# A change to a kernel

A Trainium2 kernel in raw Bass. Each change is traced through the code before it is run; then its result is given, and at the end why.

## The inputs

From the reference program:

~~~python
kernel_name = 'mk_adaln_d1_jaxref_r8_1b7f66'
_drawn_inputs = setup_inputs
def setup_inputs(seed: int=0):
    np.random.seed(seed)
    _w = jnp.asarray
    def _L0_attn_setup():
        import jax, jax.numpy as jnp
        import numpy as np
        B, T, C = (2, 256, 128)
        DIM, H = (128, 16)
        HD = DIM // H
        key = jax.random.key(seed)
        ks = jax.random.split(key, 6)
        s_in = 1.0 / np.sqrt(C)
        s_proj = 1.0 / np.sqrt(DIM)
        return {'x': jax.random.normal(ks[0], (B, T, C), dtype=jnp.float32), 'Wqkv': jax.random.normal(ks[1], (C, 3 * DIM), dtype=jnp.float32) * s_in, 'bqkv': jnp.zeros((3 * DIM,), dtype=jnp.float32), 'r_sigma': jnp.float32(0.1), 'Wproj': jax.random.normal(ks[2], (DIM, C), dtype=jnp.float32) * s_proj, 'bproj': jnp.zeros((C,), dtype=jnp.float32)}
    _L0_attn_in = _L0_attn_setup()
    def _L0_ffn_setup():
        import jax, jax.numpy as jnp
        import numpy as np
        B, T, D_IN, D_OUT = (4, 256, 128, 128)
        N_EXPERTS, N_ACTIVE = (8, 2)
        key = jax.random.key(seed)
        k1, k2, k3, k4, k5 = jax.random.split(key, 5)
        s_in = 1.0 / np.sqrt(D_IN)
        x = jax.random.normal(k1, (B, T, D_IN), dtype=jnp.float32)
        w_router = jax.random.uniform(k2, (N_EXPERTS, D_IN), jnp.float32, -s_in, s_in)
        b_router = jax.random.uniform(k3, (N_EXPERTS,), jnp.float32, -s_in, s_in)
        w_experts = jax.random.uniform(k4, (N_EXPERTS, D_OUT, D_IN), jnp.float32, -s_in, s_in)
        b_experts = jax.random.uniform(k5, (N_EXPERTS, D_OUT), jnp.float32, -s_in, s_in)
        return {'x': x, 'w_router': w_router, 'b_router': b_router, 'w_experts': w_experts, 'b_experts': b_experts}
    _L0_ffn_in = _L0_ffn_setup()
    _L0_c = _w((lambda *s: np.random.randn(*s).astype(np.float32) * 0.05)(16, 128))
    _L0_wmod = _w((lambda *s: np.random.randn(*s).astype(np.float32) * 0.05)(128, 6 * 128) * 128 ** (-0.5))
    _d = {'L0_attn_x': _L0_attn_in['x'], 'L0_attn_Wqkv': _L0_attn_in['Wqkv'], 'L0_attn_bqkv': _L0_attn_in['bqkv'], 'L0_attn_r_sigma': _L0_attn_in['r_sigma'], 'L0_attn_Wproj': _L0_attn_in['Wproj'], 'L0_attn_bproj': _L0_attn_in['bproj'], 'L0_ffn_w_router': _L0_ffn_in['w_router'], 'L0_ffn_b_router': _L0_ffn_in['b_router'], 'L0_ffn_w_experts': _L0_ffn_in['w_experts'], 'L0_ffn_b_experts': _L0_ffn_in['b_experts'], 'L0_c': _L0_c, 'L0_wmod': _L0_wmod}
    _x0 = _d['L0_attn_x']
    _d['L0_attn_x'] = jax.random.normal(jax.random.fold_in(jax.random.key(seed), 1), (16, 256, 128), dtype=_x0.dtype)
    del _x0
    return _d
def setup_inputs(seed=0):
    import zlib
    import numpy as np
    out = dict(_drawn_inputs(seed))
    spreads = {'L0_attn_bqkv': (0.0, 0.1), 'L0_attn_bproj': (0.0, 0.614)}
    factors = {'L0_ffn_b_experts': 8.0}
    for name, (base, spread) in spreads.items():
        noise = np.random.default_rng([zlib.crc32(name.encode()), seed]).standard_normal(out[name].shape)
        drawn = base * np.exp(spread * noise) if base else spread * noise
        out[name] = jnp.asarray(drawn.astype(out[name].dtype))
    for name, factor in factors.items():
        out[name] = (out[name] * factor).astype(out[name].dtype)
    return out
~~~

## The kernel

This version passes the check below. Parts that the changes do not touch are left out, as marked.

~~~python
from contextlib import ExitStack
import concourse.bass as bass
from concourse import mybir
F32 = mybir.dt.float32
F32R = mybir.dt.float32r
U32 = mybir.dt.uint32
ALU = mybir.AluOpType
ACT = mybir.ActivationFunctionType
AX = mybir.AxisListType
LN_EPS = 1e-5
GATE_MIN = 0.25
def adaln_block(nc, x, w_qkv, b_qkv, sigma, w_proj, b_proj, w_router, b_router, w_experts, b_experts, cond, w_mod, out):
    NB, T, C = x.shape
    P = 128
    NT = T // P
    NE = w_router.shape[0]
    HD = 8
    H = C // HD
    R = 4
    G = H // R
    ROWS = P // R
    VH = 40
    NC = 4
    EC = NE // NC
    STEPS = NE * NT
    HE = NE // 2
    WIDE = NB - 3
    NQKV = 3 * C
    NN = 2 * R * 2 * G
    xv = x.rearrange("b (p t) c -> b p (t c)", t=NT)
    ov = out.rearrange("b (p t) c -> b p (t c)", t=NT)
    rb_dram = nc.dram_tensor("rb_rows", [NB, 3 * C], F32).ap()
    with ExitStack() as ctx:
        def sb(name, shape, dt=F32):
            return ctx.enter_context(nc.sbuf_tensor(name, shape, dt))
        def sem(name):
            return ctx.enter_context(nc.semaphore(name))
        scores = ctx.enter_context(nc.psum_tensor("scores", [P, R, NT * T], F32))
        att_ps = ctx.enter_context(nc.psum_tensor("att_ps", [P, 512], F32))
        ffn_ps = ctx.enter_context(nc.psum_tensor("ffn_ps", [P, 512], F32))
        mid_ps = ctx.enter_context(nc.psum_tensor("mid_ps", [P, 512], F32))
        qkv_ps = ctx.enter_context(nc.psum_tensor("qkv_ps", [P, 512], F32))
        x_all = sb("x_all", [P, NB, NT * C])
        rb_all = sb("rb_all", [P, NB, 3 * C])
# ... lines 45 to 47 left out
        wqk_sb = sb("wqk_sb", [P, 2, C])
# ... lines 49 to 68 left out
        scale_col = sb("scale_col", [P, 2, NB])
        shift_col = sb("shift_col", [P, 2, NB])
# ... lines 71 to 79 left out
        nw_pick = sb("nw_pick", [P, R, G])
        nw = sb("nw", [P, R, 2, G])
        stats = sb("stats", [P, 2, 2, 6])
# ... lines 83 to 89 stand in the diff
        norm_hi = sb("norm_hi", [P, T], F32R)
        norm_parts = sb("norm_parts", [P, T], F32R)
        st = sb("st", [P, 2, G, 2 * T], F32R)
        vpad = sb("vpad", [P, 2, NT, H, VH])
# ... lines 94 to 103 left out
        eq = sb("eq", [P, NT, 2, NE])
        mask = sb("mask", [P, 2, NT, 2, NE], F32R)
# ... lines 106 to 111 stand in the diff
        ld_gate = sem("ld_gate")
        ld_x = sem("ld_x")
        ld_x0 = sem("ld_x0")
        ld_x1 = sem("ld_x1")
        ld_xb = (sem("ld_xb0"), sem("ld_xb1"))
# ... lines 117 to 126 left out
        ld_rb = (sem("ld_rb0"), sem("ld_rb1"))
        st_in = (sem("st_in0"), sem("st_in1"))
        stored = sem("stored")
# ... lines 130 to 137 left out
        vpad1_ok = sem("vpad1_ok")
# ... lines 139 to 146 left out
        mod_sb = sem("mod_sb")
# ... lines 148 to 159 left out
        wet_sb = sem("wet_sb")
        wr_sb_ok = sem("wr_sb_ok")
        bn1 = sem("bn1")
        ve1 = sem("ve1")
        rstd1 = sem("rstd1")
        xn_ok = sem("xn_ok")
        xt_ps = sem("xt_ps")
        h1_ok = sem("h1_ok")
        qk_ps = sem("qk_ps")
        qkf_ok = sem("qkf_ok")
        hi_ok = sem("hi_ok")
        lo_ok = sem("lo_ok")
        sq_ok = sem("sq_ok")
        n_ps = sem("n_ps")
        nh_ok = sem("nh_ok")
        norm_ok = sem("norm_ok")
        v_ps = sem("v_ps")
        v_ok = sem("v_ok")
        qk_a = sem("qk_a")
        qk_b = sem("qk_b")
# ... lines 180 to 186 left out
        x1_ok = sem("x1_ok")
# ... lines 188 to 191 left out
        x2t_ps = sem("x2t_ps")
        h2_ok = sem("h2_ok")
# ... lines 194 to 198 left out
        logit_ok = sem("logit_ok")
# ... lines 200 to 204 left out
        m_sb = sem("m_sb")
        b_ps = sem("b_ps")
# ... lines 207 to 212 stand in the diff
        res_ok = sem("res_ok")
        prod_ok = sem("prod_ok")
# ... lines 215 to 217 left out
        last_ok = sem("last_ok")
        def has(b):
# ... lines 220 to 226 stand in the diff
                return (qkv_ps[:, :], scores[:, 0, :], scores[:, 1, :], scores[:, 3, :])[c]
            return (ffn_ps[:, :], att_ps[:, :], qkv_ps[:, :], scores[:, 1, :])[c]
# ... lines 229 to 235 stand in the diff
            if b < WIDE:
                return mid_ps[:, T:T + NT * C]
            return mid_ps[:, 0:NT * C] if b < NB - 1 else scores[:, 2, 0:NT * C]
# ... lines 239 to 244 left out
        def steps(b, n):
            return STEPS * b + n - (STEPS // 2 if b == NB - 1 else 0)
        hl_f = hl[:, :, :].bitcast(F32)
# ... lines 248 to 251 left out
        def _(sp):
# ... lines 253 to 257 left out
            sp.dma_start(sig[:, 0:1], sigma.partition_broadcast(1)).then_inc(ld_sig, 16)
            sp.dma_start(we_sb[:, :, :], w_experts.rearrange("e o d -> o e d")).then_inc(ld_we, 16)
            sp.dma_start(wr_sb[:, :], w_router).then_inc(ld_wr, 16)
            sp.dma_start(bp16[:, :], b_proj.partition_broadcast(NB)).then_inc(ld_bp, 16)
            sp.dma_start(wproj_sb[:, :], w_proj).then_inc(ld_proj, 16)
            sp.dma_start(br_all[:, :], b_router.partition_broadcast(P)).then_inc(ld_br, 16)
            sp.dma_start(be_sb[0:NE, :], b_experts).then_inc(ld_be, 16)
            sp.dma_start(be_sb[NE:2 * NE, :], b_experts).then_inc(ld_be, 16)
            def stack(b):
                par = b % 2
# ... lines 268 to 273 stand in the diff
                sp.dma_start(st_f[1:P:4, par, :, :], hl_f[:, 0:4:3, :]).then_inc(done, 16)
                if b > 0:
                    sp.dma_start(st_f[2:P:4, par, :, :], hl_f[:, 1:3, :]).then_inc(done, 16)
                sp.wait_ge(norm_ok, b + 1)
                if b == 0:
                    sp.dma_start(st_f[11:P:16, par, :, T:2 * T], np_f[NN // 2:NN, :]).then_inc(done, 16)
                else:
                    for t in range(NT):
# ... lines 282 to 307 stand in the diff
        def _(pool):
            nc.gpsimd.memset(ident[:, :], 0.0).then_inc(ident_z, 1)
# ... lines 310 to 318 left out
            def preset(par, half):
                nc.gpsimd.tensor_copy(st[:, par, :, half * T:(half + 1) * T],
                                      ones_col[:, half:half + 1].unsqueeze(1).broadcast_to([P, G, T])).then_inc(st_ok[par], 1)
            def rsqrt(n, b, par, bn, ve_ok, rstd_ok):
                pool.wait_ge(bn, b + 1)
                nc.gpsimd.tensor_tensor(ve[:, n, :], stats[:, n, par, 2:6:3], eps[:, :], ALU.add).then_inc(ve_ok, 1)
                pool.wait_ge(ve_ok, b + 1)
                nc.gpsimd.tensor_tensor(rstd[:, n, :], ve[:, n, :], expo[:, :], ALU.pow).then_inc(rstd_ok, 1)
            def normalise(b, par):
                pool.wait_ge(rstd1, b + 1)
                for t in range(NT):
                    i = nc.gpsimd.tensor_scalar(xn[:, par, t * C:(t + 1) * C], x_all[:, b, t * C:(t + 1) * C],
                                                stats[:, 0, par, 3 * t + 1:3 * t + 2], rstd[:, 0, t:t + 1], ALU.subtract, ALU.mult)
                i.then_inc(xn_ok, 1)
            def gate(b):
                par = b % 2
# ... lines 335 to 343 stand in the diff
                nc.gpsimd.tensor_tensor(x_all[:, b, :], x_all[:, b, :], gated[:, par, :], ALU.add).then_inc(res_ok, 1)
            def weigh(k):
                par = k % 2
                pool.wait_ge(ld_rb[par], 16 * (k // 2 + 1))
                if k == 0:
                    pool.wait_ge(ld_proj, 16)
                else:
                    pool.wait_ge(proj_ps, k)
# ... lines 352 to 385 stand in the diff
                q = (b - 1) % 2
                wide = gated[:, q, :].rearrange("p (t c) -> p t c", t=NT)
                for e in range(1, NE // 2):
# ... lines 389 to 391 left out
                    nc.gpsimd.tensor_tensor(wide, wide if e > 1 else prod[:, 0, :, :], prod[:, e, :, :], ALU.add).then_inc(sum_ok, 1)
                pool.wait_ge(acc_step, steps(b, 0))
                pool.wait_ge(sum_ok, NE // 2 - 1)
                nc.gpsimd.tensor_tensor(wide, wide, acc[:, q, 0, :, :], ALU.add).then_inc(sum_ok, 1)
# ... lines 396 to 404 left out
        def _(act):
# ... lines 406 to 411 left out
            def preset():
                act.wait_ge(cols_ok, 1)
                nc.scalar.copy(st[:, 0, :, T:2 * T], ones_col[:, 1:2].unsqueeze(1).broadcast_to([P, G, T])).then_inc(st_ok[0], 1)
# ... lines 415 to 420 left out
            def high_parts():
                act.wait_ge(qkf_ok, 1)
                nc.scalar.copy(hl[:, 0:4:2, :], qkf[:, :, :]).then_inc(hi_ok, 1)
            def norm_high(b):
                act.wait_ge(n_ps, b + 1)
                nc.scalar.copy(norm_hi[norm_tile(b)], qkv_ps[norm_tile(b)]).then_inc(nh_ok, 1)
# ... lines 427 to 433 left out
            def exp(k, g, half):
                n = G * k + g
                act.wait_ge((qk_a, qk_b)[half], n + 1)
                if k > 0:
                    act.wait_ge(pv_done, n - G + 1)
                nc.scalar.activation(probs[:, g, 2 * half:2 * half + 2, :], scores[:, 2 * half:2 * half + 2, :], ACT.Exp,
                                     scale=two_sigma).then_inc((exp_a, exp_b)[half], 1)
            def start_acc(b):
# ... lines 442 to 444 left out
                nc.scalar.copy(acc[:, b % 2, 0, :, :].rearrange("p t c -> p (t c)"), b_bank(b)).then_inc(acc_init, 1)
            def heads_out(b):
                act.wait_ge(pv_done, G * (b + 1))
                nc.scalar.copy(o_sb[:, :], att_ps[:, 0:T]).then_inc(o_ok, 1)
            def second_norm(b):
                act.wait_ge(x2t_ps, b + 1)
                if b > 0:
                    act.wait_ge(h2_parts, b)
                nc.scalar.activation(h2[:, :], mid_ps[:, 0:T], ACT.Identity, bias=shift_col[:, 1, b:b + 1],
                                     scale=scale_col[:, 1, b:b + 1]).then_inc(h2_ok, 1)
# ... lines 455 to 466 stand in the diff
                    nc.scalar.mul(sig[:, 1:2], sig[:, 0:1], 2.0).then_inc(sig_ok, 1)
                    first_low_rows()
                    first_norm_rows()
                    act.wait_ge(sig_ok, 1)
# ... lines 471 to 494 stand in the diff
                exp(b, 0, 0)
                exp(b, 0, 1)
                heads_out(b - 1)
# ... lines 498 to 534 left out
        def _(dve):
# ... lines 536 to 606 left out
            def experts(b, c):
# ... lines 608 to 625 left out
                for e in range(EC):
                    for t in range(NT):
# ... lines 628 to 630 left out
                        if j < NT and b == NB - 1:
                            dve.wait_ge(gated_ok, b - 1)
                            dve.wait_ge(mask_ok, b + 1)
                            v.tensor_scalar(acc[:, q, 0, t, :], y, m, None, ALU.mult).then_inc(acc_step, 1)
                            continue
                        if j < NT:
                            dve.wait_ge(acc_init, b - WIDE + 1)
                        else:
                            dve.wait_ge(acc_step, steps(b, j - NT + 1))
# ... lines 640 to 645 stand in the diff
                                bqk_col[:, :].unsqueeze(2).broadcast_to([P, 2, T]), ALU.add).then_inc(qkf_ok, 1)
            def high_parts(b):
                dve.wait_ge(st_in[(b - 1) % 2], stacked(b - 1))
                v.tensor_tensor(hl[:, 0:4:2, :], qkv_ps[:, :].rearrange("p (a n) -> p a n", a=2),
                                bqk_col[:, :].unsqueeze(2).broadcast_to([P, 2, T]), ALU.add).then_inc(hi_ok, 1)
            def norm_rows(b):
                dve.wait_ge(n_ps, b + 1)
                if b == 0:
                    v.tensor_copy(norm_hi[norm_tile(b)], qkv_ps[norm_tile(b)]).then_inc(nh_ok, 1)
                dve.wait_ge(nh_ok, b + 1)
                if b == 0:
                    dve.wait_ge(nw_ok, 3)
                tile = norm_tile(b)
                v.scalar_tensor_tensor(norm_parts[tile], norm_hi[tile].bitcast(F32), lo_col[tile[0], :], qkv_ps[tile],
                                       ALU.mult, ALU.add).then_inc(norm_ok, 1)
            def values(b):
                dve.wait_ge(v_ps, b + 1)
                if b == 1:
                    dve.wait_ge(vpad1_ok, 1)
                v.tensor_tensor(vpad[:, b % 2, :, :, 0:HD],
                                v_bank(b)[:, 0:NT * C].rearrange("p (t h d) -> p t h d", t=NT, d=HD),
                                bq_all[:, 2 * C:3 * C].rearrange("p (h d) -> p h d", d=HD).unsqueeze(1).broadcast_to([P, NT, H, HD]),
                                ALU.add).then_inc(v_ok, 1)
            def first_residual(b):
                dve.wait_ge(proj_ps, b + 1)
                dve.wait_ge(xp_ok, b + 1)
                v.tensor_tensor(x_all[:, b, :], p_bank(b)[:, 0:NT * C], x_all[:, b, :], ALU.add).then_inc(x1_ok, 1)
            def second_stats(b):
                dve.wait_ge(x1_ok, b + 1)
                ln_stats(1, b, b % 2, bn2)
            def normalise(b):
                par = b % 2
                dve.wait_ge(rstd2, b + 1)
                for t in range(NT):
                    i = v.tensor_scalar(x2n[:, par, t * C:(t + 1) * C], x_all[:, b, t * C:(t + 1) * C],
                                        stats[:, 1, par, 3 * t + 1:3 * t + 2], rstd[:, 1, t:t + 1], ALU.subtract, ALU.mult)
                i.then_inc(x2n_ok, 1)
# ... lines 683 to 706 stand in the diff
                i.then_inc(top_ok, 1)
                dve.wait_ge(top_ok, b + 1)
# ... lines 709 to 715 left out
                v.tensor_tensor(mask[:, b % 2, :, :, :], eq[:, :, 0:1, :].broadcast_to([P, NT, 2, NE]),
                                eq[:, :, 1:2, :].broadcast_to([P, NT, 2, NE]), ALU.add).then_inc(mask_ok, 1)
            def split_weights():
                dve.wait_ge(wet_sb, 1)
                v.tensor_copy(we_hi[:, :], we_t[:, :]).then_inc(we_hi_ok, 1)
                dve.wait_ge(we_hi_ok, 1)
                v.tensor_tensor(we_lo[:, :], we_t[:, :], we_hi[:, :].bitcast(F32), ALU.subtract).then_inc(we_ok, 1)
            def first_stats(b):
                if b <= 2:
                    dve.wait_ge((ld_x, ld_x0, ld_x1)[b], 16)
                elif b >= 4:
# ... lines 727 to 745 stand in the diff
                    modulation(1)
                    gate_rows()
                    expert_weights(0)
                    queries_keys(1)
# ... lines 750 to 800 stand in the diff
                experts(b - 2, 2)
            def tail():
                b = NB - 1
                first_residual(b)
                second_stats(b)
# ... lines 806 to 811 stand in the diff
                experts(b, 1)
                par = b % 2
                dve.wait_ge(last_ps, 1)
                dve.wait_ge(acc_step, steps(b, STEPS // 2))
                wide = acc[:, par, 0, :, :].rearrange("p t c -> p (t c)")
                v.tensor_tensor(wide, wide, b_bank(b), ALU.add).then_inc(last_step, 1)
                dve.wait_ge(last_step, 1)
                v.tensor_tensor(acc[:, par, 0, :, :], acc[:, par, 0, :, :], rb_all[:, b, 2 * C:3 * C].unsqueeze(1).broadcast_to([P, NT, C]),
                                ALU.mult).then_inc(last_step, 1)
# ... lines 821 to 830 left out
        def _(pe):
            def warm_up(n, w=P, bank=None):
                for _ in range(n):
                    pe.matmul(scores[:, R - 1, 0:w] if bank is None else bank[:, 0:w], ident[:, :], ident[:, 0:w], start=True, stop=True)
# ... lines 835 to 863 left out
            def qk_scores(k, g):
# ... lines 865 to 872 left out
                for t in range(NT):
                    for r in range(R):
                        rows = slice(r * ROWS, (r + 1) * ROWS)
# ... lines 876 to 879 left out
                        if t == NT - 1 and r % 2 == 1:
                            i.then_inc((qk_a, qk_b)[r // 2], 1)
            def pv(b, g, halves=range(NT)):
                if 0 in halves:
                    pe.wait_ge(exp_a, G * b + g + 1)
                    pe.wait_ge(exp_b, G * b + g + 1)
                    if g == 0:
                        pe.wait_ge(v_ok, b + 1)
# ... lines 888 to 894 stand in the diff
                    for r in range(R):
                        heads = vpad[:, b % 2, t, r * G:(r + 1) * G, :].rearrange("p h w -> p (h w)")
                        i = pe.matmul(att_ps[r * ROWS:(r + 1) * ROWS, 0:T], heads[:, g * ROWS:(g + 1) * ROWS],
                                      probs[:, g, r, t * T:(t + 1) * T], start=(g == 0 and t == 0), stop=(g == G - 1 and t == NT - 1))
                if NT - 1 in halves:
                    i.then_inc(pv_done, 1)
            def strips(n=R):
# ... lines 902 to 922 stand in the diff
            def norms(b):
                pe.wait_ge(sq_ok, b + 1)
                if b == 0:
                    pe.wait_ge(nw_ok, 3)
                else:
                    pe.wait_ge(hi_ok, b + 1)
                rows, tokens = norm_tile(b)
# ... lines 930 to 935 left out
            def turn_x(b):
                pe.wait_ge(xn_ok, b + 1)
# ... lines 938 to 946 stand in the diff
            def project(b):
                pe.wait_ge(o_ok, b + 1)
                pe.wait_ge(wg_ok, b + 1)
                if b == 0:
                    pe.wait_ge(wet_sb, 1)
                elif b < NB - 1:
                    pe.wait_ge(logit_ok, b)
                for t in range(NT):
                    tokens = o_sb[:, t * P:(t + 1) * P]
                    for m in strips():
                        i = pe.matmul(p_bank(b)[m, t * C:(t + 1) * C], tokens[:, m], wg[:, :], start=True, stop=True)
# ... lines 958 to 963 stand in the diff
                    pe.wait_ge(acc_init, b - WIDE)
                for t in range(NT):
                    i = pe.transpose(mid_ps[:, t * P:(t + 1) * P], x2n[:, b % 2, t * C:(t + 1) * C], ident[:, :])
# ... lines 967 to 972 stand in the diff
                        i = pe.matmul(mid_ps[m, t * NE:(t + 1) * NE], tokens[:, m], wr_t[:, :], start=True, stop=True)
                i.then_inc(r_ps, 1)
            def turn_mask(b):
                if b == 0:
# ... lines 977 to 984 stand in the diff
                for t in range(NT):
                    i = pe.transpose(m_bank(b)[:, t * P:(t + 1) * P].bitcast(F32R),
                                     mask[:, b % 2, t, :, :].rearrange("p a e -> p (a e)"), ident_r[:, :])
                i.then_inc(m_ps, 1)
# ... lines 989 to 996 stand in the diff
                    i = pe.matmul(b_bank(b)[:, t * C:(t + 1) * C], mask_t[:, t * P:(t + 1) * P], be_parts[:, :],
                                  start=b < NB - 1 or t == 0, stop=b < NB - 1)
                if b < NB - 1:
                    i.then_inc(b_ps, 1)
# ... lines 1001 to 1006 left out
            def experts(b, c):
                if c == 0:
# ... lines 1009 to 1019 stand in the diff
                elif b == NB - 2 and c == 0:
                    pe.wait_ge(acc_step, steps(b - 1, 3 * EC * NT))
                elif b == NB - 1 and c == 3:
                    pe.wait_ge(acc_step, steps(b - 1, EC * NT))
# ... lines 1024 to 1060 left out
            def step(k):
# ... lines 1062 to 1064 left out
                if k == -2:
                    turn_x(0)
# ... lines 1067 to 1114 stand in the diff
                qk_scores(b, 1)
                expert_bias(b - 3)
# ... lines 1117 to 1174 left out
~~~

## The check

Each version is built for the chip and then run in the instruction-level simulator with its race detector on. The run must end, and the outputs must be finite and agree with the reference within bounds. A version can fail by a data race, a semaphore race, a deadlock, NaN or inf, wrong values, a read of memory that it has not written, or a refusal by the build. The simulator fills memory that was never written with NaN and refuses most reads of bytes that still belong to an earlier tile. The race detector takes semaphore waits and drains, with what follows from them, as order. Queue order serves between TensorE's matmuls and transposes, except in the row-tile case below; on another engine it does not order a compute instruction's write after an earlier compute instruction's read, whatever the distance. It also counts as data races, when nothing orders them, two engines on one PSUM bank and 32-partition quadrant, reads included; two matmuls from different row tiles of one tiling mode into one bank and quadrant; and two Pool instructions in which different Q7 cores both read or both write the same 16 partitions, the cores being counted from each operand's start partition. A wait on an engine's compute instruction covers its earlier compute instructions. Most reads of SBUF or PSUM bytes last written under another tensor's name are refused, padding included.

## Change 1, to the kernel above

~~~diff
--- before.py
+++ after.py
@@ -83,7 +83,7 @@
         ve = sb("ve", [P, 2, NT])
         rstd = sb("rstd", [P, 2, NT])
         xn = sb("xn", [P, 2, NT * C])
-        h1 = sb("h1", [P, T])
+        h1 = sb("h1", [P, 2, T])
         qkf = sb("qkf", [P, 2, T])
         sq = sb("sq", [P, 2, T])
         hl = sb("hl", [P, 4, T], F32R)
@@ -106,6 +106,7 @@
         mask_t = sb("mask_t", [2 * NE, T], F32R)
         acc = sb("acc", [P, 2, 2, NT, C])
         gated = sb("gated", [P, 2, NT * C])
+        bias_sb = sb("bias_sb", [P, NT * C])
         prod = sb("prod", [P, NE, NT, C])
         ld_c = sem("ld_c")
         ld_mod = sem("ld_mod")
@@ -207,6 +208,7 @@
         acc_init = sem("acc_init")
         bias_in = sem("bias_in")
         both_ok = sem("both_ok")
+        bias_out = sem("bias_out")
         f_ps = sem("f_ps")
         acc_step = sem("acc_step")
         gated_ok = sem("gated_ok")
@@ -220,7 +222,7 @@
             return 0 <= b < NB
         def f_bank(b, c):
             if b <= NB - 4:
-                return (qkv_ps, ffn_ps, att_ps if b < NB - 4 else qkv_ps, ffn_ps)[c][:, :]
+                return ((att_ps, qkv_ps, ffn_ps, att_ps) if b < NB - 4 else (qkv_ps, ffn_ps, qkv_ps, ffn_ps))[c][:, :]
             if b == NB - 3:
                 return (qkv_ps, ffn_ps)[c % 2][:, :]
             if b == NB - 2:
@@ -229,7 +231,7 @@
         def x_bank(b):
             return qkv_ps[:, 0:T] if b < 2 else mid_ps[:, T:2 * T]
         def v_bank(b):
-            return qkv_ps if b > 0 else ffn_ps
+            return ffn_ps
         def p_bank(b):
             return mid_ps if b < NB - 1 else scores[:, 2, :]
         def b_bank(b):
@@ -268,6 +270,9 @@
                 done = st_in[par]
                 if b < 2:
                     sp.wait_ge(st_ok[b], 2)
+                else:
+                    sp.wait_ge(qk_a, G * (b - 1))
+                    sp.wait_ge(qk_b, G * (b - 1))
                 sp.wait_ge(hi_ok, b + 1)
                 sp.dma_start(st_f[0:P:4, par, :, :], hl_f[:, 0:4:2, :]).then_inc(done, 16)
                 sp.wait_ge(lo_ok, b + 1)
@@ -282,26 +287,31 @@
                         sp.dma_start(st_f[3:P:16, par, :, t * P:(t + 1) * P], np_f[2 * t * ROWS:(2 * t + 1) * ROWS, 0:P]).then_inc(done, 16)
                         sp.dma_start(st_f[11:P:16, par, :, T + t * P:T + (t + 1) * P],
                                      np_f[(2 * t + 1) * ROWS:(2 * t + 2) * ROWS, 0:P]).then_inc(done, 16)
+            def rows(b):
+                sp.dma_start(rb_all[:, b, :], rb_dram[b].partition_broadcast(P)).then_inc(ld_rb[b % 2], 16)
             def step(k):
-                if has(k + 1):
+                if k >= 0 and has(k + 4):
+                    sp.dma_start(x_all[:, k + 4, :], xv[k + 4]).then_inc(ld_xb[k % 2], 16)
+                if k <= 1:
                     stack(k + 1)
+                    if k >= 0:
+                        rows(k + 1)
+                if k >= 1 and has(k + 2):
+                    stack(k + 2)
+                    rows(k + 2)
                 if k == -1:
                     sp.dma_start(x_all[:, 2:4, :], xv[2:4].rearrange("b p n -> p b n")).then_inc(ld_x1, 16)
                     sp.wait_ge(gates_ok, 2)
                     sp.dma_start(rb_dram, rb16[:, :]).then_inc(st_rb, 16)
                     sp.wait_ge(st_rb, 16)
                     sp.dma_start(rb_all[:, 0, :], rb_dram[0].partition_broadcast(P)).then_inc(ld_rb[0], 16)
-                if has(k) and has(k + 1):
-                    sp.dma_start(rb_all[:, k + 1, :], rb_dram[k + 1].partition_broadcast(P)).then_inc(ld_rb[(k + 1) % 2], 16)
-                if k >= 0 and has(k + 4):
-                    sp.dma_start(x_all[:, k + 4, :], xv[k + 4]).then_inc(ld_xb[k % 2], 16)
-                if has(k - 3):
-                    if k - 3 == NB - 1:
+                if has(k - 4):
+                    if k - 4 == NB - 1:
                         sp.wait_ge(last_ok, 1)
                     else:
-                        sp.wait_ge(res_ok, k - 2)
-                    sp.dma_start(ov[k - 3], x_all[:, k - 3, :]).then_inc(stored, 16)
-            for k in range(-1, NB + 3):
+                        sp.wait_ge(res_ok, k - 3)
+                    sp.dma_start(ov[k - 4], x_all[:, k - 4, :]).then_inc(stored, 16)
+            for k in range(-1, NB + 4):
                 step(k)
             sp.wait_ge(stored, 16 * NB)
         @block.gpsimd
@@ -335,9 +345,11 @@
                 wide = gated[:, par, :].rearrange("p (t c) -> p t c", t=NT)
                 pool.wait_ge(acc_step, STEPS * (b + 1))
                 if b < WIDE:
-                    pool.wait_ge(bias_in, b + 1)
                     nc.gpsimd.tensor_tensor(wide, acc[:, par, 0, :, :], acc[:, par, 1, :, :], ALU.add).then_inc(both_ok, 1)
                     pool.wait_ge(both_ok, b + 1)
+                    pool.wait_ge(bias_in, b + 1)
+                    nc.gpsimd.tensor_tensor(gated[:, par, :], gated[:, par, :], bias_sb[:, :], ALU.add).then_inc(bias_out, 1)
+                    pool.wait_ge(bias_out, b + 1)
                 nc.gpsimd.tensor_tensor(wide, wide if b < WIDE else acc[:, par, 0, :, :],
                                         rb_all[:, b, 2 * C:3 * C].unsqueeze(1).broadcast_to([P, NT, C]), ALU.mult).then_inc(gated_ok, 1)
                 pool.wait_ge(gated_ok, b + 1)
@@ -352,34 +364,41 @@
                 nc.gpsimd.tensor_tensor(wg[:, :], wproj_sb[:, :], rb_all[:, k, 0:C], ALU.mult).then_inc(wg_ok, 1)
                 xs = x_all[:, k, :].rearrange("p (t c) -> p t c", t=NT)
                 nc.gpsimd.tensor_tensor(xs, xs, rb_all[:, k, C:2 * C].unsqueeze(1).broadcast_to([P, NT, C]), ALU.add).then_inc(xp_ok, 1)
+            def first_norm(b):
+                rsqrt(0, b, b % 2, bn1, ve1, rstd1)
+                normalise(b, b % 2)
+            def parts(b):
+                pool.wait_ge(qkf_ok, b + 1)
+                nc.gpsimd.tensor_tensor(sq[:, :, :], qkf[:, :, :], qkf[:, :, :], ALU.mult).then_inc(sq_ok, 1)
+                pool.wait_ge(hi_ok, b + 1)
+                nc.gpsimd.tensor_tensor(hl[:, 1:4:2, :], qkf[:, :, :], hl_f[:, 0:4:2, :], ALU.subtract).then_inc(lo_ok, 1)
             def step(k):
-                par = k % 2
-                if k < 0:
-                    rsqrt(0, k + 2, par, bn1, ve1, rstd1)
-                    if k == -1:
-                        normalise(k + 2, par)
-                        pool.wait_ge(norm_ok, 1)
-                        preset(1, 0)
-                        preset(1, 1)
-                        nc.gpsimd.memset(vpad[:, 1, :, :, :].rearrange("p t h w -> p (t h w)"), 0.0).then_inc(vpad1_ok, 1)
-                if has(k + 1) and k >= 0:
-                    pool.wait_ge(qkf_ok, k + 2)
-                    nc.gpsimd.tensor_tensor(sq[:, :, :], qkf[:, :, :], qkf[:, :, :], ALU.mult).then_inc(sq_ok, 1)
-                    pool.wait_ge(hi_ok, k + 2)
-                    nc.gpsimd.tensor_tensor(hl[:, 1:4:2, :], qkf[:, :, :], hl_f[:, 0:4:2, :], ALU.subtract).then_inc(lo_ok, 1)
+                if k == -2:
+                    rsqrt(0, 0, 0, bn1, ve1, rstd1)
+                    return
+                if k == -1:
+                    first_norm(1)
+                    pool.wait_ge(norm_ok, 1)
+                    preset(1, 0)
+                    preset(1, 1)
+                    nc.gpsimd.memset(vpad[:, 1, :, :, :].rearrange("p t h w -> p (t h w)"), 0.0).then_inc(vpad1_ok, 1)
+                    return
+                if k <= 1:
+                    parts(k + 1)
+                if has(k + 2):
+                    first_norm(k + 2)
+                weigh(k)
+                if has(k - 4):
+                    gate(k - 4)
+                if k > 0 and has(k + 2):
+                    parts(k + 2)
                 if has(k - 1):
                     rsqrt(1, k - 1, (k + 1) % 2, bn2, ve2, rstd2)
-                if has(k + 2) and k >= 0:
-                    rsqrt(0, k + 2, par, bn1, ve1, rstd1)
-                    normalise(k + 2, par)
-                if has(k - 3):
-                    gate(k - 3)
-                if has(k):
-                    weigh(k)
             def tail():
                 b = NB - 1
                 rsqrt(1, b, b % 2, bn2, ve2, rstd2)
                 pool.wait_ge(x2n_ok, NB)
+                gate(b - 3)
                 gate(b - 2)
                 pool.wait_ge(h2_hi_ok, NB)
                 nc.gpsimd.tensor_tensor(h2_lo[:, b % 2, :], h2[:, :], h2_hi[:, b % 2, :].bitcast(F32), ALU.subtract).then_inc(h2_parts, 1)
@@ -455,12 +474,18 @@
             def mask_rows(b):
                 act.wait_ge(m_ps, b + 1)
                 nc.scalar.copy(mask_t[:, :], mid_ps[0:2 * NE, 0:T]).then_inc(m_sb, 1)
+            def keep_bias(b):
+                act.wait_ge(b_ps, b + 1)
+                if b > 0:
+                    act.wait_ge(bias_out, b)
+                nc.scalar.copy(bias_sb[:, :], b_bank(b)).then_inc(bias_in, 1)
+            def first_norm(b):
+                act.wait_ge(xt_ps, b + 1)
+                if b == 0:
+                    act.wait_ge(mod_sb, 2)
+                nc.scalar.activation(h1[:, b % 2, :], x_bank(b), ACT.Identity, bias=shift_col[:, 0, b:b + 1],
+                                     scale=scale_col[:, 0, b:b + 1]).then_inc(h1_ok, 1)
             def step(k):
-                if has(k):
-                    exp(k, 0, 0)
-                    exp(k, 0, 1)
-                if has(k - 1):
-                    heads_out(k - 1)
                 if k == -1:
                     high_parts()
                     act.wait_ge(ld_sig, 16)
@@ -471,24 +496,33 @@
                     nc.scalar.reg_load(two_sigma, sig[0:1, 1:2].bitcast(U32))
                     act.wait_ge(ld_be, 32)
                     nc.scalar.copy(be_hi[:, :], be_sb[:, :]).then_inc(be_hi_ok, 1)
-                if has(k):
-                    exp(k, 1, 0)
-                    exp(k, 1, 1)
-                if has(k + 1) and k >= 0:
+                if k < 0:
+                    first_norm(k + 2)
+                    return
+                exp(k, 0, 0)
+                exp(k, 0, 1)
+                if has(k - 1):
+                    heads_out(k - 1)
+                if k > 1:
                     norm_high(k + 1)
-                if has(k):
-                    exp(k, 2, 0)
-                    exp(k, 2, 1)
-                if has(k):
-                    exp(k, 3, 0)
-                    exp(k, 3, 1)
-                if has(k + 2):
-                    act.wait_ge(xt_ps, k + 3)
-                    if k == -2:
-                        act.wait_ge(mod_sb, 2)
-                    nc.scalar.activation(h1[:, :], x_bank(k + 2), ACT.Identity, bias=shift_col[:, 0, k + 2:k + 3],
-                                         scale=scale_col[:, 0, k + 2:k + 3]).then_inc(h1_ok, 1)
-                if has(k - 1):
+                exp(k, 1, 0)
+                exp(k, 1, 1)
+                if k <= 1:
+                    norm_high(k + 1)
+                if has(k - 4):
+                    keep_bias(k - 4)
+                if has(k - 2):
+                    second_norm(k - 2)
+                if k > 0 and has(k + 2):
+                    first_norm(k + 2)
+                exp(k, 2, 0)
+                exp(k, 2, 1)
+                exp(k, 3, 0)
+                exp(k, 3, 1)
+                if k == 0:
+                    first_norm(k + 2)
+                if k == NB - 2:
+                    keep_bias(k - 3)
                     second_norm(k - 1)
             def last():
                 b = NB - 1
@@ -640,6 +674,8 @@
                         v.scalar_tensor_tensor(acc[:, q, 0, t, :], y, m, acc[:, q, 0, t, :], ALU.mult, ALU.add).then_inc(acc_step, 1)
             def queries_keys(b):
                 dve.wait_ge(qk_ps, b + 1)
+                if b >= 2:
+                    dve.wait_ge(lo_ok, b)
                 if b == 0:
                     dve.wait_ge(bqk_ok, 1)
                 v.tensor_tensor(qkf[:, :, :], qkv_ps[:, :].rearrange("p (a n) -> p a n", a=2),
@@ -683,24 +719,24 @@
             def mask_rows(b):
                 dve.wait_ge(m_ps, b + 1)
                 v.tensor_copy(mask_t[:, :], m_bank(b)).then_inc(m_sb, 1)
-            def add_bias(b):
+            def keep_bias(b):
                 dve.wait_ge(b_ps, b + 1)
-                dve.wait_ge(acc_step, STEPS * (b + 1))
-                wide = acc[:, b % 2, 1, :, :].rearrange("p t c -> p (t c)")
-                v.tensor_tensor(wide, wide, b_bank(b), ALU.add).then_inc(bias_in, 1)
+                dve.wait_ge(bias_out, b)
+                v.tensor_copy(bias_sb[:, :], b_bank(b)).then_inc(bias_in, 1)
             def split_h2(b):
                 par = b % 2
                 dve.wait_ge(h2_ok, b + 1)
                 v.tensor_copy(h2_hi[:, par, :], h2[:, :]).then_inc(h2_hi_ok, 1)
                 dve.wait_ge(h2_hi_ok, b + 1)
                 v.tensor_tensor(h2_lo[:, par, :], h2[:, :], h2_hi[:, par, :].bitcast(F32), ALU.subtract).then_inc(h2_parts, 1)
-            def choose(b):
+            def take_logits(b):
                 dve.wait_ge(r_ps, b + 1)
                 if b == 0:
                     dve.wait_ge(ld_br, 16)
                     dve.wait_ge(slot_ok, 1)
                 v.tensor_tensor(logit[:, :, :], mid_ps[:, 0:NT * NE].rearrange("p (t e) -> p t e", t=NT),
                                 br_all[:, :].unsqueeze(1).broadcast_to([P, NT, NE]), ALU.add).then_inc(logit_ok, 1)
+            def choose(b):
                 dve.wait_ge(logit_ok, b + 1)
                 for t in range(NT):
                     i = v.max(top[:, t, :], logit[:, t, :])
@@ -727,19 +763,16 @@
                     dve.wait_ge(ld_xb[b % 2], 16 * (b // 2 - 1))
                 ln_stats(0, b, b % 2, bn1)
             def step(k):
-                if has(k - 3):
-                    experts(k - 3, 1)
-                if k < 0:
-                    first_stats(k + 2)
                 if k == -2:
+                    first_stats(0)
                     silu()
                     first_normalise()
                     modulation(0)
+                    return
                 if k == -1:
+                    first_stats(1)
                     bias_columns()
-                if k == -1:
-                    queries_keys(k + 1)
-                if k == -1:
+                    queries_keys(0)
                     first_parts()
                     norm_rows(0)
                     values(0)
@@ -750,51 +783,57 @@
                     high_parts(1)
                     expert_weights(1)
                     return
-                if k == -2:
-                    return
+                if k == 0:
+                    first_stats(2)
+                if k == 1:
+                    queries_keys(2)
+                    high_parts(2)
                 if has(k + 1):
-                    if k > 0:
-                        queries_keys(k + 1)
-                        high_parts(k + 1)
+                    norm_rows(k + 1)
+                if has(k - 3):
+                    mask_rows(k - 3)
+                    experts(k - 3, 0)
+                    experts(k - 3, 1)
+                    experts(k - 3, 2)
+                if has(k - 2):
+                    take_logits(k - 2)
+                if has(k - 3):
+                    experts(k - 3, 3)
+                if k > 0 and has(k + 2):
+                    queries_keys(k + 2)
+                    high_parts(k + 2)
+                if has(k - 1):
+                    first_residual(k - 1)
+                    second_stats(k - 1)
                 if has(k - 2):
                     choose(k - 2)
-                if has(k - 3):
-                    experts(k - 3, 2)
-                if has(k - 1):
-                    first_residual(k - 1)
                 if has(k + 1):
-                    norm_rows(k + 1)
-                if has(k - 1):
-                    second_stats(k - 1)
-                if has(k + 2):
-                    first_stats(k + 2)
-                if has(k - 3):
-                    experts(k - 3, 3)
+                    values(k + 1)
+                if has(k + 3):
+                    first_stats(k + 3)
+                if has(k - 2):
+                    split_h2(k - 2)
                 if has(k - 1):
                     normalise(k - 1)
-                if has(k + 1):
-                    values(k + 1)
-                if has(k - 2):
-                    split_h2(k - 2)
-                if has(k - 3):
-                    add_bias(k - 3)
                 if k == 0:
                     split_weights()
-                if has(k - 2):
+                if k == NB - 2:
                     mask_rows(k - 2)
                     experts(k - 2, 0)
             def last():
                 b = NB - 1
                 experts(b - 3, 1)
+                take_logits(b - 2)
                 choose(b - 2)
                 experts(b - 3, 2)
                 first_residual(b - 1)
+                keep_bias(b - 3)
                 second_stats(b - 1)
                 split_h2(b - 2)
                 normalise(b - 1)
                 experts(b - 3, 3)
-                add_bias(b - 3)
                 experts(b - 2, 0)
+                take_logits(b - 1)
                 choose(b - 1)
                 split_h2(b - 1)
                 experts(b - 2, 1)
@@ -806,6 +845,7 @@
                 experts(b - 2, 3)
                 normalise(b)
                 experts(b - 1, 2)
+                take_logits(b)
                 choose(b)
                 experts(b - 1, 3)
                 experts(b, 0)
@@ -888,7 +928,7 @@
                         if b > 0:
                             pe.wait_ge(o_ok, b)
                             if 3 <= b < NB - 1:
-                                pe.wait_ge(acc_step, STEPS * (b - 3) + 3 * EC * NT)
+                                pe.wait_ge(acc_step, STEPS * (b - 2))
                         else:
                             pe.wait_ge(wr_sb_ok, 1)
                 for t in halves:
@@ -902,21 +942,25 @@
                 return [slice(j * (P // n), (j + 1) * (P // n)) for j in range(n)]
             def qk_rows(b):
                 pe.wait_ge(h1_ok, b + 1)
-                if b >= 4:
-                    pe.wait_ge(acc_step, STEPS * (b - 4) + EC * NT)
+                if b >= 5:
+                    pe.wait_ge(acc_step, STEPS * (b - 5) + 2 * HE)
                 elif b >= 2:
-                    pe.wait_ge(v_ok, b)
+                    pe.wait_ge(norm_ok, b)
                 if b == 0:
                     pe.wait_ge(wqk_ok, 1)
                 for a in range(2):
                     for m in strips():
-                        i = pe.matmul(qkv_ps[m, a * T:(a + 1) * T], wqk_sb[:, a, m], h1[:, :], start=True, stop=True)
+                        i = pe.matmul(qkv_ps[m, a * T:(a + 1) * T], wqk_sb[:, a, m], h1[:, b % 2, :], start=True, stop=True)
                 i.then_inc(qk_ps, 1)
             def values(b):
-                if b > 0:
-                    pe.wait_ge(norm_ok, b + 1)
+                if b == 1:
+                    pe.wait_ge(wet_sb, 1)
+                elif b >= 4:
+                    pe.wait_ge(acc_step, STEPS * (b - 4) + 3 * HE)
+                elif b > 1:
+                    pe.wait_ge(v_ok, b)
                 for t in range(NT):
-                    tokens = h1[:, t * P:(t + 1) * P]
+                    tokens = h1[:, b % 2, t * P:(t + 1) * P]
                     for m in strips():
                         i = pe.matmul(v_bank(b)[m, t * C:(t + 1) * C], tokens[:, m], wqkv_sb[:, 2 * C:3 * C], start=True, stop=True)
                 i.then_inc(v_ps, 1)
@@ -938,9 +982,14 @@
                 if b == 1:
                     pe.wait_ge(v_ok, b)
                     pe.wait_ge(norm_ok, b)
-                elif b > 3:
-                    if b > 4:
-                        pe.wait_ge(bias_in, b - 4)
+                if b == 2:
+                    pe.wait_ge(wet_sb, 1)
+                if b > 3:
+                    pe.wait_ge(x1_ok, b - 3)
+                if b > 4:
+                    pe.wait_ge(logit_ok, b - 4)
+                if b > 5:
+                    pe.wait_ge(bias_in, b - 5)
                 for t in range(NT):
                     i = pe.transpose(x_bank(b)[:, t * P:(t + 1) * P], xn[:, b % 2, t * C:(t + 1) * C], ident[:, :])
                 i.then_inc(xt_ps, 1)
@@ -958,6 +1007,8 @@
                 i.then_inc(proj_ps, 1)
             def turn_x2(b):
                 pe.wait_ge(x2n_ok, b + 1)
+                if b > 0:
+                    pe.wait_ge(logit_ok, b)
                 if 2 <= b < WIDE + 2:
                     pe.wait_ge(bias_in, b - 1)
                 if b > WIDE:
@@ -967,6 +1018,8 @@
                 i.then_inc(x2t_ps, 1)
             def router(b):
                 pe.wait_ge(h2_ok, b + 1)
+                if b < WIDE:
+                    pe.wait_ge(h1_ok, min(b + 5, NB))
                 for t in range(NT):
                     tokens = h2[:, t * P:(t + 1) * P]
                     for m in strips(R if b < NB - 1 else 1):
@@ -977,8 +1030,7 @@
                     pe.wait_ge(ident_r_ok, 1)
                 pe.wait_ge(mask_ok, b + 1)
                 if b < WIDE:
-                    if b > 0:
-                        pe.wait_ge(acc_step, steps(b, 0))
+                    pe.wait_ge(v_ok, b + 4)
                 elif b < NB - 2:
                     pe.wait_ge(x1_ok, b + 2)
                     pe.wait_ge(bias_in, b)
@@ -989,8 +1041,10 @@
             def expert_bias(b):
                 pe.wait_ge(m_sb, b + 1)
                 if b < WIDE:
-                    pe.wait_ge(h1_ok, min(b + 5, NB))
                     pe.wait_ge(logit_ok, b + 2)
+                    pe.wait_ge(x1_ok, min(b + 3, NB - 2))
+                    if b == WIDE - 1:
+                        pe.wait_ge(h2_ok, b + 2)
                 if b == 0:
                     pe.wait_ge(be_ok, 1)
                 for t in range(NT):
@@ -1009,11 +1063,17 @@
                     pe.wait_ge(h2_parts, b + 1)
                     if b == 0:
                         pe.wait_ge(we_ok, 1)
-                if b <= NB - 4 and c == 0:
-                    pe.wait_ge(v_ok, b + 4)
-                elif b <= NB - 4 and c == 2 and b < NB - 4:
+                if b < NB - 4 and c == 0:
                     pe.wait_ge(o_ok, b + 3)
-                elif b <= NB - 4 and c == 1:
+                elif b < NB - 4 and c == 1:
+                    pe.wait_ge(norm_ok, b + 5)
+                elif b < NB - 4 and c == 2:
+                    pe.wait_ge(m_sb, b + 1)
+                elif b < NB - 4:
+                    pe.wait_ge(acc_step, steps(b, HE))
+                elif b == NB - 4 and c == 0:
+                    pe.wait_ge(norm_ok, NB)
+                elif b == NB - 4 and c == 1:
                     pe.wait_ge(m_sb, b + 1)
                 elif b <= NB - 3:
                     pe.wait_ge(acc_step, steps(b, (c - 1) * EC * NT))
@@ -1067,48 +1127,52 @@
                     warm_up(2)
                     return
                 qk_scores(k, 0)
-                if has(k + 1):
+                if k <= 1:
                     qk_rows(k + 1)
                 if has(k - 1):
-                    pv(k - 1, 2, (1,))
-                if has(k - 1):
+                    pv(k - 1, 2)
                     pv(k - 1, 3)
+                if k > 1:
+                    norms(k + 1)
+                qk_scores(k, 1)
+                if k <= 1:
+                    norms(k + 1)
+                if has(k - 4):
+                    expert_bias(k - 4)
+                if has(k - 3):
+                    turn_mask(k - 3)
+                    experts(k - 3, 0)
+                    experts(k - 3, 1)
+                    experts(k - 3, 2)
+                if has(k - 2):
+                    turn_x2(k - 2)
+                if k > 0 and has(k + 2):
+                    turn_x(k + 2)
+                if has(k - 3):
+                    experts(k - 3, 3)
+                qk_scores(k, 2)
                 if has(k - 2):
                     router(k - 2)
-                qk_scores(k, 1)
-                if k == 0:
-                    pe.wait_ge(wr_sb_ok, 1)
-                    warm_up(3, P, att_ps)
-                if has(k - 3):
-                    expert_bias(k - 3)
-                    experts(k - 3, 2)
-                    experts(k - 3, 3)
+                if k > 0 and has(k + 2):
+                    qk_rows(k + 2)
+                values(k + 1)
                 if has(k - 1):
                     project(k - 1)
-                if has(k + 1):
-                    norms(k + 1)
+                qk_scores(k, 3)
+                pv(k, 0)
+                pv(k, 1)
                 if k == 0:
-                    warm_up(2, P, att_ps)
-                qk_scores(k, 2)
-                pv(k, 0)
-                if has(k + 1):
-                    values(k + 1)
-                pv(k, 1)
-                qk_scores(k, 3)
-                pv(k, 2, (0,))
-                if has(k - 2):
+                    turn_x(k + 2)
+                if k == NB - 2:
+                    expert_bias(k - 3)
                     turn_mask(k - 2)
                     experts(k - 2, 0)
-                if has(k - 1):
                     turn_x2(k - 1)
-                if has(k + 2):
-                    turn_x(k + 2)
-                if has(k - 2):
                     experts(k - 2, 1)
             def last():
                 b = NB - 1
                 qk_scores(b, 0)
-                pv(b - 1, 2, (1,))
+                pv(b - 1, 2)
                 router(b - 2)
                 pv(b - 1, 3)
                 experts(b - 3, 2)
~~~

### Trace

1. The diff in order.
 - SBUF: `h1` gets two slots and `bias_sb` is new. Semaphore `bias_out` is new.
 - `f_bank`: for b < 12 it is (att, qkv, ffn, att), for b = 12 (qkv, ffn, qkv, ffn). `v_bank` is always `ffn_ps`.
 - SP: `stack` gains `qk_a`/`qk_b` waits and runs one block earlier; stores run one block later.
 - Pool: `gate` adds `bias_sb` and increments `bias_out`. `gate` runs at k-4, and `first_norm`/`parts` are reordered.
 - ACT: `keep_bias` and `first_norm` are new, and `second_norm(k-2)` now precedes `first_norm(k+2)`.
 - DVE: `add_bias` becomes `keep_bias`, `take_logits` is split from `choose`, and the step is reordered.
 - PE: waits change in `pv`, `qk_rows`, `values`, `turn_x`, `turn_x2`, `router`, `turn_mask`, `expert_bias` and `experts`. The step is reordered, with `turn_x2(k-2)` followed directly by `turn_x(k+2)`.

2. Constants: NB=16, T=256, C=128, NT=2, NE=8, EC=2, HE=4, STEPS=16, WIDE=13, G=4. Each `experts` chunk makes 4 steps.

3. Can `h1[:, b % 2, :]` be overwritten while in use? `first_norm(b)` waits `xt_ps` at b+1. PE issues `turn_x(b)` after `qk_rows(b-2)` and `values(b-2)`. At b=3 (k=1) the older reader is `values(1)` from k=0. The Trainium skill's TensorE page says matmuls complete in program order, so this closes. On the reading side, `h1_ok` at b+1 covers the write.

4. Is `qkv_ps` free for `qk_rows`? At k=3 it is `qk_rows(5)`, which waits `acc_step` ≥ 8. Chunk 1 of block 0 ends at 8, so its reads are over. At k=0..2 `norm_ok` covers the norm reads. At k=13, `qk_rows(15)` waits 168, which is 16*10+8. Closed.

5. Is `ffn_ps` free for `values`? At b=4, `acc_step` ≥ 12 is the end of chunk 2 of block 0, which used `ffn_ps`. At b=15, 16*11+12=188 plays the same part. At b=1, `wet_sb` is waited. At b=2 and 3, `v_ok` ≥ b covers the last `values`. Closed.

6. Expert banks at k=3, b=0: chunk 0 in att waits `o_ok` ≥ 3, so `heads_out(2)` has read. Chunk 1 in qkv waits `norm_ok` ≥ 5, so `norm_rows(4)` has read. Chunk 2 in ffn waits `m_sb` ≥ 1. Chunk 3 in att waits `acc_step` ≥ 4, the end of chunk 0. At k=14, `experts(12, 0)` in qkv follows `turn_mask(12)`, which waits `v_ok` ≥ 16. DVE reaches that count after `experts(11, 3)`. Closed.

7. `bias_sb`: `keep_bias(b)` waits `bias_out` ≥ b and `gate(b)` waits `bias_in` ≥ b+1. The first write precedes the first read. `keep_bias(12)` in DVE `last()` needs `gate(11)`. If Pool runs `step(15)`, that gate follows `weigh(15)`, which needs `project(14)`, whose `logit_ok` ≥ 14 comes from `take_logits(13)`, issued earlier on DVE. No cycle shows in the printed lines. The waits inside `start_acc` are left out.

8. `mid_ps` carries most traffic: `turn_x2` writes columns 0:256, `x_bank(b)` for b ≥ 2 is `mid_ps[:, T:2 * T]`, `b_bank` is the upper half, `p_bank` the lower. T fp32 is 1 KiB, so both halves share one 2 KiB bank in all four quadrants.

9. Which reads does `turn_x(b)` wait for? At b=k+2 the waits are `xn_ok` ≥ k+3, `x1_ok` ≥ k-1, `logit_ok` ≥ k-2 and `bias_in` ≥ k-3. They cover `first_residual(k-2)`, `take_logits(k-3)` and `keep_bias(k-4)`. The remaining reader in this stretch is `second_norm(k-2)`.

10. `second_norm` is `act.wait_ge(x2t_ps, b + 1)` and then an activation reading `mid_ps[:, 0:T]`, followed by `h2_ok`. At k=2, PE issues `turn_x2(0)`, which brings `x2t_ps` to 1, and then `turn_x(4)`. Can `turn_x(4)` be held until `h2_ok` is 1? Its waits are `xn_ok` ≥ 5 and `x1_ok` ≥ 1; the branches for b > 4 and b > 5 are skipped. `x1_ok` ≥ 1 is `first_residual(0)`, which precedes `turn_x2(0)`.

11. Could `xn_ok` ≥ 5 follow `second_norm(0)` indirectly? It comes from Pool `first_norm(4)` at k=2, fed by `bn1` from `first_stats(4)`, issued by DVE at k=1. Pool issues it before `weigh(2)`. None of that chain waits on `h2_ok` 1. DVE's `split_h2(0)`, which does, stands at the end of DVE step 2.

12. Does ACT order it the other way, with `second_norm(0)` after `turn_x(4)`? The old ACT step ran the `xt_ps` wait and the first activation before `second_norm(k - 1)`, so that read stood behind `turn_x(k + 2)`. The new step runs `second_norm(k - 2)` first and only then `first_norm(k + 2)`, which waits `xt_ps` ≥ 5. Before that stand `exp(2,1,*)`, whose PE producers precede `turn_x2(0)`. So ACT knows nothing of `turn_x(4)` when it reads.

13. A PE transpose into `mid_ps[:, 256:512]` and an ACT read of `mid_ps[:, 0:256]` are therefore unordered. Disjoint columns do not help: the Trainium skill's PSUM page says any two engines on one bank and quadrant collide, reads included. PE queue order relates only the two transposes.

14. Is this confined to k=2? At k=7, `turn_x2(5)` is followed by `turn_x(9)` with `logit_ok` ≥ 5, `x1_ok` ≥ 6 and `bias_in` ≥ 4; `h2_ok` 6 is still absent. At k=13, `turn_x(15)` after `turn_x2(11)` is alike. `router(k-2)` does wait `h2_ok`, but PE issues it later.

15. A neighbouring place for contrast: `project(k-1)` writes `mid_ps` after `router(k-2)` and waits `logit_ok` ≥ k-1, so the logits are read. `router` waits `h1_ok` ≥ k+3, which covers the `x_bank` read. Those are covered.

16. Ranking: no earlier fault appears in the startup trips, and no printed deadlock is met before k=2. The missing order between `turn_x(4)` and `second_norm(0)` holds whatever the timing and recurs through k=13. The forecast is a bank conflict on `mid_ps` reported as a data race.

Verdict before the run: it fails with a data race (chance of passing: 7 in 100).

### Result

The version failed with a data race.

~~~text
PsumBankConflict: PSUM bank conflict (core 0): PE WRITE(mid_ps) and the earlier Activation READ(mid_ps) both use PSUM bank 6, partitions 0-31, and nothing orders them: the earlier instruction is Activation instruction #41 and engine PE is only synchronized with Activation instructions through #36.
Prior Instruction I-866 : ACT Activation wait:S[x2t_ps]>=1 out=[dt.float32@h2_set:[[256, 128], [1, 256]]] in=[dt.float32@mid_ps_set:[[512, 128], [1, 256]], dt.float32@shift_col_set+16:[[32, 128], [1, 1]], dt.float32@scale_col_set+16:[[32, 128], [1, 1]], 0] func=ActivationFunctionType.Identity  update:S[h2_ok]++1
Current Instruction I-2896 :  PE Matmult wait:S[x1_ok]>=1 out=[dt.float32@mid_ps_set+256:[[512, 128], [1, 128]]] in=[dt.float32@ident_set:[[128, 128], [1, 128]], dt.float32@xn_set:[[512, 128], [1, 128]]] start_tensor_calc=True stop_tensor_calc=True is_transpose=True tile_size=(128, 128) tile_position=(0, 0) 
~~~

## Trying a fix

Steps 10 to 13 found this. Current I-2896, waiting x1_ok >= 1, is the first transpose of turn_x(4); prior I-866, Activation #41, is second_norm(0), with PE synchronized only through #36. A repair must make every turn_x(b) from b = 4 wait for second_norm(b - 4).

~~~diff
--- before.py
+++ after.py
@@ -987,4 +987,5 @@
                 if b > 3:
                     pe.wait_ge(x1_ok, b - 3)
+                    pe.wait_ge(h2_ok, b - 3)
                 if b > 4:
                     pe.wait_ge(logit_ok, b - 4)
~~~

At k >= 2, turn_x(k + 2) now waits h2_ok >= k - 1, the count of second_norm(k - 2). ACT issues that read before first_norm(k + 2), and its transpose input comes from turn_x2(k - 2), issued earlier by PE, so no cycle appears. In the trips of `step`, the other printed mid_ps reads look covered through logit_ok, x1_ok, bias_in and h1_ok. The remaining risk is a second fault hidden in left-out lines or in the last trips. Chance of passing: 80 in 100.

The patched version passed the check.

The pass confirms that ordering `turn_x(b)` behind `second_norm(b - 4)` removes the conflict; the patched version was not run on a chip. The patch cures the fault. It gives up the freedom of `turn_x(k + 2)`, and of PE work queued behind it, to start before that read ends. The cause's "must make every turn_x(b) from b = 4 wait" is too strong: an ACT read ordered after the transpose would also serve.

## Why change 1 failed

The deciding rule, that any two engines on one bank and quadrant need an order, reads included, stands in the description of the check and in the Trainium skill's PSUM page; the message applies it to a PE write and an Activation read. That page reports a collision error and wrong read data, so a chip would be harmed when the accesses overlap (not run).

Before the change, ACT waited `xt_ps` ≥ k+3 ahead of `second_norm(k - 1)`, so its read came after the transpose.

The trace in hindsight. The forecast was right. Step 10 decided it; steps 11 and 12 closed the indirect orders.

Step 8, "`b_bank` is the upper half", holds only for blocks 0 to 12: blocks 13 and 14 use `mid_ps[:, 0:NT * C]` and block 15 uses `scores[:, 2, 0:NT * C]`. Its "`p_bank` the lower" fails for block 15, where `p_bank` is `scores[:, 2, :]`. Step 11, "stands at the end of DVE step 2", is false: `normalise(1)` follows `split_h2(0)`. Step 1, "runs one block earlier", holds for `stack` only from block 3 on: the branch `if k <= 1:` keeps blocks 0 to 2 at `stack(k + 1)`. None of these touches the finding.

Step 7 rests partly on left-out lines, `start_acc` and the Pool loop ("If Pool runs `step(15)`"). Its deadlock doubt is settled for the simulator by the patched version, which keeps those lines. The later trips in step 14 were not shown to fail: the report names the pair at k=2.

To carry over. When a change reorders two accesses to one PSUM bank and quadrant on one engine, check whether the wait of the access now moved later was what ordered the other against a different engine's access there, even in other columns.
